# A change to a kernel

A Trainium2 kernel in raw Bass. Each change is traced through the code before it is run; then its result is given, and at the end why.

## The inputs

From the reference program:

~~~python
kernel_name = 'mk_vit_tower_d2_tok_img768_r4_24424e'
~~~

The reference program's inputs, by name, type and shape:

~~~text
x: float32 [64, 3, 64, 64]
L0_tok_ln_gamma: float32 [3840]
L0_tok_ln_beta: float32 [3840]
L0_tok_w: float32 [3840, 192]
L0_tok_b: float32 [192]
L0_attn_w_qkv: float32 [192, 576]
L0_attn_b_qkv: float32 [576]
L0_attn_scale: float32 [12]
L0_attn_w_proj: float32 [192, 192]
L0_attn_b_proj: float32 [192]
L0_ffn_gumbel_weights: float32 [3]
L0_ffn_n1l_g: float32 [192]
L0_ffn_n1l_b: float32 [192]
L0_ffn_n1s_g: float32 [192]
L0_ffn_n1s_b: float32 [192]
L0_ffn_w_qkv: float32 [192, 576]
L0_ffn_w_proj: float32 [192, 192]
L0_ffn_b_proj: float32 [192]
L0_ffn_n2l_g: float32 [192]
L0_ffn_n2l_b: float32 [192]
L0_ffn_n2s_g: float32 [192]
L0_ffn_n2s_b: float32 [192]
L0_ffn_w_fc1: float32 [192, 768]
L0_ffn_b_fc1: float32 [768]
L0_ffn_w_fc2: float32 [768, 192]
L0_ffn_b_fc2: float32 [192]
L1_attn_W_attn: float32 [576, 192]
L1_attn_W_out: float32 [192, 192]
L1_attn_lambda_q1: float32 [8]
L1_attn_lambda_k1: float32 [8]
L1_attn_lambda_q2: float32 [8]
L1_attn_lambda_k2: float32 [8]
L1_ffn_Wg: float32 [192, 4]
L1_ffn_bg: float32 [4]
L1_ffn_We: float32 [4, 192, 8]
L1_ffn_be: float32 [4, 8]
L1_ffn_W1: float32 [4, 8, 192, 768]
L1_ffn_b1: float32 [4, 8, 768]
L1_ffn_W2: float32 [4, 8, 768, 192]
L1_ffn_b2: float32 [4, 8, 192]
~~~

## The kernel

This version passes the check below. Parts that the changes do not touch are left out, as marked.

~~~python
from contextlib import ExitStack
import numpy as np
import concourse.bass as bass
from concourse import mybir
from concourse.alu_op_type import AluOpType as ALU
ACT = mybir.ActivationFunctionType
F32 = mybir.dt.float32
U32 = mybir.dt.uint32
I32 = mybir.dt.int32
AX_X = mybir.AxisListType.X
P = 128
B, NCH, IMG, PATCH = 64, 3, 64, 16
SIDE = IMG // PATCH
NTOK = SIDE * SIDE
TOK = B * NTOK
T = TOK // P
TB = P // NTOK
QUAD = 32
QB = QUAD // NTOK
D = 192
HC = D // 2
H, HH, HD = 12, 6, 16
HALF = TOK // 2
IB = B // 2
HID = 768
MC = HID // P
NSH = 5
NF = NCH * ((PATCH + 2) ** 2 - 4)
FC, FP = 8, NF // 8
NPATCH = PATCH * PATCH * NSH * NCH
KEEP = (D, D // 2, D // 3)
G, E, KG, KE = 4, 8, 2, 4
NE = G * E
EPS_LN, EPS_GATE = 1e-5, 1e-6
LAMBDA_INIT = 0.8 - 0.6 * float(np.exp(-0.3 * 12))
KSEL = KG * KE
SLOTS = TOK + P
META = 1 + NE
ROWN = D + META
GROUPS = ((0, 4), (4, 8))
NEG = -1.0e30
def tower_order():
    def attn(L, lo, hi):
        return [("av", L, s) for s in range(lo, hi)]
    def last(lo, hi):
        return [("D", "D", s) for s in range(lo, hi)]
    return (
        [("tok", "T", 0), ("ln", "A", 0), ("xT", "A", 0), ("tok", "T", 1), ("qk", "A", 0), ("ln", "A", 1), ("V", "A", 0),
         ("front", "A", 0), ("xT", "A", 1), ("qk", "A", 1), ("V", "A", 1), ("gumbel", "B", 0), ("back", "A", 0)]
        + attn("A", 0, 2) + [("front", "A", 1)] + attn("A", 2, 3) + [("back", "A", 1)] + attn("A", 3, 7)
        + [("ln", "z", 0)] + attn("A", 7, 8) + [("ln", "B", 0)] + attn("A", 8, 9) + [("xT", "B", 0), ("qk", "B", 0)]
        + attn("A", 9, T + 3) + [("V", "B", 0), ("front", "B", 0), ("ln", "z", 1), ("ln", "B", 1), ("back", "B", 0), ("xT", "B", 1), ("qk", "B", 1)]
        + attn("B", 0, 2) + [("V", "B", 1), ("front", "B", 1)] + attn("B", 2, 3) + [("back", "B", 1)] + attn("B", 3, 7)
        + [("ln", "M", 0)] + attn("B", 7, 8) + [("lambda", "D", 0)] + attn("B", 8, 9) + [("xT", "M", 0), ("fc1", "M", 0)]
# ... lines 55 to 57 left out
def pixel_layout():
    order = [(c, i, j) for c in range(NCH) for i in range(-1, PATCH + 1) for j in range(-1, PATCH + 1)
             if not (i in (-1, PATCH) and j in (-1, PATCH))]
    moves = [(0, 0), (0, -1), (0, 1), (-1, 0), (1, 0)]
    rows = np.full((NSH, NF), -1, np.int64)
    for f, (c, i, j) in enumerate(order):
        for v, (di, dj) in enumerate(moves):
            pi, pj = i - di, j - dj
            if 0 <= pi < PATCH and 0 <= pj < PATCH:
                rows[v, f] = (pi * PATCH + pj) * NSH * NCH + v * NCH + c
    return order, rows
def repeat(ap, axis, n):
    ap = ap.unsqueeze(axis)
    shape = list(ap.shape)
    shape[axis] = n
    return ap.broadcast_to(shape)
def vit_tower(nc, a, out):
    ctx = ExitStack()
    with ctx:
        def sb(name, shape, dtype=F32):
            return ctx.enter_context(nc.sbuf_tensor(name, shape, dtype))
        dispatch = nc.dram_tensor("dispatch", (NE * SLOTS, ROWN), F32, kind="Internal").ap()
        summed = nc.dram_tensor("summed", (TOK + P, D), F32, kind="Internal").ap()
        sems = {}
        def sem(name):
            if name not in sems:
                sems[name] = ctx.enter_context(nc.semaphore(name))
            return sems[name]
        ident = sb("ident", [P, P])
        ones = sb("ones", [P, P])
        blockmask = sb("blockmask", [P, QB])
        headmask = sb("headmask", [HC, HH])
        selfmask = sb("selfmask", [HC, NTOK])
        tri = sb("tri", [P, E * E])
        cnt = sb("cnt", [FP, FC])
        gamma5 = sb("gamma5", [FP, NSH, FC])
        beta5 = sb("beta5", [FP, NSH, FC])
        minus_half = sb("minus_half", [P, T])
        rows_sb = sb("rows_sb", [1, 2048])
        cols_sb = sb("cols_sb", [HC, 24])
        b1_sb = sb("b1_sb", [P, MC])
        gum = sb("gum", [P, 5])
        lamv = sb("lamv", [P, 4, 8])
        lam = sb("lam", [P, 8])
        headfac = sb("headfac", [P, 2, H])
        wab = sb("wab", [HC, 2 * 2 * 3 * D])
        weights = {L: wab[:, n * 6 * D:(n + 1) * 6 * D].rearrange("p (k n) -> p k n", k=2) for n, L in enumerate("AB")}
        weights["D"] = sb("wqkvD", [HC, 2, 3 * D])
        wout = {L: sb(f"wout{L}", [HC, 2, D]) for L in "ABDS"}
        w1 = sb("w1", [HC, 2, HID])
        w2 = sb("w2", [P, MC, D])
        w2small = sb("w2small", [P, MC * sum(KEEP)])
        w2s = [w2small[:, MC * sum(KEEP[:i]):MC * sum(KEEP[:i + 1])].rearrange("p (m n) -> p m n", m=MC) for i in range(3)]
        mo_w1 = [w1, wab[:, 0:2 * HID].rearrange("p (k m) -> p k m", k=2)]
        mo_w2 = [w2, w2small[:, 0:MC * D].rearrange("p (m d) -> p m d", m=MC)]
        mo_b1 = [sb(f"mo_b1{u}", [P, MC]) for u in range(2)]
        slot1 = sb("slot1", [P, NE])
        prefix = sb("prefix", [P, P])
        steps = sb("steps", [P, T - 1])
        slots_u = sb("slots_u", [P, T, KSEL], U32)
        starts = sb("starts", [P, NE + 1], I32)
        counts = sb("counts", [P, NE], I32)
# ... lines 120 to 125 left out
        v_space = sb("v_space", [P, T * D + FC])
        V = v_space[:, 0:T * D].rearrange("p (t d) -> p t d", t=T)
        xT = sb("xT", [HC, 2, TOK])
        osb = sb("osb", [P, 2, D])
        oT = sb("oT", [HC, 2, 2, P])
        stats = sb("stats", [P, T, 6])
        mv = sb("mv", [P, T, 2])
        rstd = sb("rstd", [P, T])
        numbers = sb("numbers", [P, T + 1])
        tokst = sb("tokst", [P, T, 4])
        tmpt = sb("tmpt", [P, 2, D])
        colsum = sb("colsum", [P, D])
        cbias = sb("cbias", [P, D])
        smx = sb("smx", [HC, 2, IB])
        ssum = sb("ssum", [HC, 2, IB])
        srec = sb("srec", [HC, 2, IB])
        arena = sb("arena", [P, 24320])
        at = [0]
        def view(parts, n):
            v = arena[0:parts, at[0]:at[0] + n]
            at[0] += n
            return v
        xf = view(FP, FC * TOK).rearrange("p (c t) -> p c t", c=FC)
        xsq = view(FP, FC * TOK).rearrange("p (c t) -> p c t", c=FC)
        w5 = view(FP, NSH * FC * D).rearrange("p (c v n) -> p c v n", c=FC, v=NSH)
        weff = v_space[0:FP, :].rearrange("p (c n) -> p c n", c=FC)
        foldsum = z[0:FP, 0, :]
        betasum = z[0:FP, 1:1 + NSH, :]
        betaprod = xn[0:FP, 0:NSH, :]
        at[0] = 0
        qbd = [view(HC, IB * HC).rearrange("p (b h i) -> p b h i", b=IB, h=HH) for _ in range(4)]
        prob = view(HC, 2 * B * NTOK).rearrange("p (f n x) -> p f n x", f=2, n=2)
        ptbd = [view(P, H * QUAD).rearrange("p (h b i) -> p h b i", h=H, b=QB) for _ in range(2)]
        qk = view(HC, 4 * TOK).rearrange("p (o n x) -> p o n x", o=4, n=2)
        at[0] = 0
        qkD = view(P, T * 2 * D).rearrange("p (t n) -> p t n", t=T)
        prodS = [view(P, H * H * HD) for _ in range(2)]
        prodV = [view(P, H * H * HD) for _ in range(2)]
        scD = [view(P, 2 * H * H) for _ in range(3)]
        mxD = [view(P, 2 * H) for _ in range(3)]
        peff = [view(P, H * H) for _ in range(2)]
        oD = [view(P, D) for _ in range(2)]
        at[0] = 0
        hT_large = view(P, MC * HALF).rearrange("p (m t) -> p m t", m=MC)
        at[0] = 3072 + 4 * 2304 + 3 * 288 + 3 * 24 + 2 * 144 + 2 * 192
        hT = [view(P, MC * HALF).rearrange("p (m t) -> p m t", m=MC) for _ in range(3)] + [hT_large]
        at[0] = 3072 + 4 * 2304 + 3 * 288 + 3 * 24 + 2 * 144 + 2 * 192
        cmpa = view(P, 4 * NE * E)
        cmpb = view(P, 4 * NE * E)
        gwork = view(P, 2 * 4 * (G + NE) + 4 * (1 + G))
        lgG = view(P, 4 * G).rearrange("p (r e) -> p r e", e=G)
        lgE = view(P, 4 * NE).rearrange("p (r e) -> p r e", e=E)
        sel = view(P, T * NE).rearrange("p (t e) -> p t e", t=T)
        earlier = view(P, (T + 1) * NE).rearrange("p (t e) -> p t e", t=T + 1)
        key = view(P, 4 * NE).rearrange("p (t e) -> p t e", t=4)
        top8 = view(P, T * KSEL).rearrange("p (t k) -> p t k", t=T)
        tiles_f = view(P, 3 * NE).rearrange("p (a e) -> p a e", a=3)
        tilecmp = view(P, NE * (T - 1)).rearrange("p (e k) -> p e k", e=NE)
        cT = view(NE, T * P).rearrange("p (t x) -> p t x", t=T)
        y = view(P, T * D).rearrange("p (t d) -> p t d", t=T)
        xrow = view(P, T * ROWN).rearrange("p (t n) -> p t n", t=T)
        padrow = view(P, ROWN)
        assert at[0] <= 24320
        at[0] = 0
        mo_hT = view(P, MC * P).rearrange("p (m t) -> p m t", m=MC)
        mo_x = view(P, ROWN)
        mo_xT = view(HC, 2 * P).rearrange("p (k t) -> p k t", k=2)
        mo_meta = view(P, 2 * META)
        mo_res = view(P, D)
        gparts = {}
        gat = 0
        for which, r_, n_ in (("G", 4, G), ("E", 4 * G, E)):
            for part, size in (("sel", r_ * n_), ("d", r_ * n_), ("mx", r_)):
                v = gwork[:, gat:gat + size]
                gparts[which, part] = v.rearrange("p (r e) -> p r e", e=n_) if part != "mx" else v
                gat += size
        def gview(which, part):
            return gparts[which, part]
        bank = [ctx.enter_context(nc.psum_tensor(f"bank{i}", [P, 512], F32)) for i in range(8)]
# ... lines 205 to 207 left out
        def use(b, *key):
            uses[key] = (b, used[b])
            used[b] += 1
        def claim(*key):
            b, k = uses[key]
            if k:
                nc.tensor.wait_ge(free[b], k)
            return bank[b]
        def filled(eng, *key):
            b, k = uses[key]
            eng.wait_ge(full[b], k + 1)
            return bank[b]
        def was_read(eng, *key):
            b, k = uses[key]
            eng.wait_ge(free[b], k + 1)
        def full_of(*key):
            return full[uses[key][0]]
        def free_of(*key):
            return free[uses[key][0]]
        ORDER = tower_order()
        def plan(step, L, n):
# ... lines 229 to 232 left out
            elif step == "xT":
                for k in range(2):
                    use(2 + k, L, "xT", n, k)
            elif step == "qk":
                for o in range(4):
                    use(4 + o % 2, L, "qk", n, o)
            elif step == "V":
                for t in tiles:
# ... lines 241 to 254 left out
            elif step == "fc1":
                for i in (3,) if n == 0 else (2, 1, 0):
                    for m in range(MC):
                        use(2 + m, "fc1", i, m)
            elif step == "fc2":
                for t in tiles:
                    use(t % 2, "fc2", t)
            elif step == "qkv":
                for t in tiles:
                    use(4 + t % 2, L, "qk", t)
                    use(t % 2, L, "V", t)
            elif step == "D":
# ... lines 267 to 284 left out
        def load(eng, lot, dst, src):
            lots[lot] = lots.get(lot, 0) + 16
            eng.dma_start(dst, src).then_inc(sem(f"in_{lot}"), 16)
        LOT = {"const": 16 * 12, "A": 16 * 2, "B": 16 * 2, "D": 16 * 2, "mlp": 16 * 2, "small": 16 * 7,
               "route": 16 * 2}
        def loaded(eng, lot):
            eng.wait_ge(sem(f"in_{lot}"), LOT[lot])
        halves = "(k p) n -> p k n"
        MAXT = KSEL * T + NE
        ACC0 = 16
        def load_expert(eng, u, e):
            one = bass.ds(e, 1)
            eng.dma_start(mo_w1[u][:], a["moe_w1"][one].rearrange("o (k p) n -> p (o k) n", p=HC)).then_inc(sem(f"in_expert{u}"), 16)
            eng.dma_start(mo_w2[u][:], a["moe_w2"][one].rearrange("o (m p) n -> p (o m) n", p=P)).then_inc(sem(f"in_expert{u}"), 16)
            eng.dma_start(mo_b1[u][:], a["moe_b1"][one].rearrange("o p m -> p (o m)")).then_inc(sem(f"in_expert{u}"), 16)
# ... lines 300 to 358 left out
        ROW = {"tokb": 0, "bqkvA": D, "boutA": 4 * D, "boutB": 5 * D, "b2": 6 * D, "route": 7 * D,
               "boutS": 7 * D + 64, "b2S": 8 * D + 64}
        COL = {"bqkA": 0, "n1l": 4, "n1s": 8, "n2l": 12, "n2s": 16, "scaleA": 20}
        def row(name, n=D):
            return rows_sb[0:1, ROW[name]:ROW[name] + n]
        @block.gpsimd
        def _(pool):
            step = [0]
            def link(ins):
                step[0] += 1
                ins.then_inc(sem("pool_step"), 1)
                pool.wait_ge(sem("pool_step"), step[0])
# ... lines 371 to 374 left out
            def fold_sums():
                loaded(pool, "const")
                for c in range(FC):
                    pool.wait_ge(sem(f"in_pixels{c}"), 32)
                    link(tt(out=betaprod if c else betasum, in0=w5[:, c], in1=repeat(beta5[:, :, c], 2, D), op=ALU.mult))
                    if c:
                        link(tt(out=betasum, in0=betasum, in1=betaprod, op=ALU.add))
                    pool.wait_ge(sem("weff"), c + 1)
                    ins = tt(out=foldsum, in0=foldsum, in1=weff[:, c, 0:D], op=ALU.add) if c else nc.gpsimd.tensor_copy(foldsum, weff[:, c, 0:D])
                    if c < FC - 1:
                        link(ins)
                ins.then_inc(sem("fold_summed"), 1)
            def tok_rstd(n):
                s = slice(4 * n, 4 * n + 4)
                pool.wait_ge(sem("tokvar"), n + 1)
                nc.gpsimd.tensor_tensor(out=tokst[:, s, 3:4].rearrange("p t o -> p (t o)"), in0=tokst[:, s, 2:3].rearrange("p t o -> p (t o)"), in1=minus_half[:, s],
                                        op=ALU.pow).then_inc(sem("tokrstd"), 1)
            def gumbel():
# ... lines 393 to 397 left out
                def times(dst, src, g, p0, p1):
                    link(nc.gpsimd.tensor_scalar(out=dst, in0=src, scalar1=gum[p0:p1, g:g + 1], scalar2=None, op0=ALU.mult))
# ... lines 400 to 406 left out
                for i in range(3):
                    nc.gpsimd.tensor_scalar(out=w2s[i][:], in0=w2[:, :, 0:KEEP[i]], scalar1=gum[:, i:i + 1], scalar2=None, op0=ALU.mult).then_inc(sem("small_weights"), 1)
            ln = [0]
            def ln_rstd(t0, t1):
                s = slice(t0, t1)
                ln[0] += 1
                pool.wait_ge(sem("ln_stats"), ln[0])
                link(nc.gpsimd.tensor_scalar(out=rstd[:, s], in0=mv[:, s, 1:2].rearrange("p t o -> p (t o)"), scalar1=EPS_LN, scalar2=None, op0=ALU.add))
                nc.gpsimd.tensor_tensor(out=rstd[:, s], in0=rstd[:, s], in1=minus_half[:, s], op=ALU.pow).then_inc(sem("ln_rstd"), 1)
            def weigh(t):
                pool.wait_ge(sem("D_probs"), t + 1)
                was_read(pool, "D", "V", t)
                if t >= 2:
                    pool.wait_ge(sem("D_rows"), t - 1)
                p = peff[t % 2].rearrange("p (a b) -> p a b", a=H)
                v = V[:, t, :].rearrange("p (b x) -> p x b", x=HD)
                nc.gpsimd.tensor_tensor(out=prodV[t % 2].rearrange("p (a x b) -> p a x b", a=H, x=HD), in0=repeat(p, 2, HD), in1=repeat(v, 1, H), op=ALU.mult).then_inc(sem("D_weighed"), 1)
            def scatter(g):
                if g == 0:
                    was_read(pool, "fc2", T - 1)
                    link(nc.gpsimd.memset(padrow, 0.0))
                    nc.gpsimd.tensor_copy(padrow[:, D:D + 1], numbers[:, T:T + 1]).then_inc(sem("pad_ready"), 1)
                    nc.gpsimd.tensor_copy(xrow[:, :, D:D + 1], numbers[:, 0:T].unsqueeze(2)).then_inc(sem("pad_ready"), 1)
                    pool.wait_ge(sem("pad_ready"), 2)
                pool.wait_ge(sem("slots_ready"), g + 1)
                for t in range(*GROUPS[g]):
                    for k in range(KSEL):
                        pool.indirect_dma_start(out=dispatch, out_offset=bass.IndirectOffsetOnAxis(ap=slots_u[:, t, k:k + 1], axis=0),
                                                in_=xrow[:, t, :], in_offset=None).then_inc(sem("dispatched"), 16)
            fold_sums()
            for step_name, L, n in ORDER:
# ... lines 438 to 453 left out
            pool.indirect_dma_start(out=summed, out_offset=bass.IndirectOffsetOnAxis(ap=number_u[:, 0:1], axis=0),
                                    in_=padrow[:, 0:D], in_offset=None, compute_op=ALU.add).then_inc(sem("accumulated"), 16)
            with pool.Fori(0, total) as i:
                pool.wait_ge(free[0], i + (moe_base[0] + 1))
                pool.sem_inc(sem("adding"), 1)
                pool.indirect_dma_start(out=summed, out_offset=bass.IndirectOffsetOnAxis(ap=number_u[:, 0:1], axis=0),
                                        in_=mo_res, in_offset=None, compute_op=ALU.add).then_inc(sem("accumulated"), 16)
        @block.scalar
        def _(act):
# ... lines 463 to 465 left out
            AFFINE = {"A": None, "B": (COL["n1l"], COL["n1s"]), "M": (COL["n2l"], COL["n2s"]), "D": None}
            def transposed(L, n):
                for k in range(2):
                    ps = filled(act, L, "xT", n, k)
                    dst = xT[:, k, n * HALF:(n + 1) * HALF]
                    if AFFINE[L]:
                        c = AFFINE[L][n] + k
                        ins = nc.scalar.activation(dst, ps[0:HC, :], ACT.Identity, scale=cols_sb[:, c:c + 1], bias=cols_sb[:, c + 2:c + 3])
                    else:
                        ins = nc.scalar.activation(dst, ps[0:HC, :], ACT.Copy)
                    ins.then_inc(free_of(L, "xT", n, k), 1)
            def route(g, t0, t1):
                for t in range(t0, t1):
                    ps = filled(act, "R", "xT", t)
                    nc.scalar.activation(xT[:, :, t * P:(t + 1) * P], ps[0:HC, 0:2 * P].rearrange("p (k x) -> p k x", k=2), ACT.Copy).then_inc(free_of("R", "xT", t), 1)
                act.wait_ge(sem("gate_shifted"), 2 * g + 1)
                nc.scalar.activation(gview("G", "d"), gview("G", "d"), ACT.Exp).then_inc(sem("gate_exp"), 1)
                act.wait_ge(sem("gate_shifted"), 2 * g + 2)
                nc.scalar.activation(gview("E", "d"), gview("E", "d"), ACT.Exp).then_inc(sem("gate_exp"), 1)
            def store_qk(L, n):
                for o in range(4):
                    ps = filled(act, L, "qk", n, o)
                    if L == "A":
                        ins = nc.scalar.activation(qk[:, o, n, :], ps[0:HC, :], ACT.Identity, bias=cols_sb[:, COL["bqkA"] + o:COL["bqkA"] + o + 1])
                    else:
                        ins = nc.scalar.activation(qk[:, o, n, :], ps[0:HC, :], ACT.Copy)
                    ins.then_inc(free_of(L, "qk", n, o), 1)
            def store_v(L, n):
                for t in range(4 * n, 4 * n + 4):
                    ps = filled(act, L, "V", t)
                    nc.scalar.activation(V[:, t, :], ps[:, 0:D], ACT.Copy).then_inc(free_of(L, "V", t), 1)
            def exps(L, n):
                for f in range(2):
                    if L == "A":
                        act.wait_ge(sem("A_shifted"), 2 * n + f + 1)
                    else:
                        was_read(act, L, "score", n, f)
                    p = prob[:, f, n, :]
                    nc.scalar.activation(p, p, ACT.Exp, scale={"A": 1.0, "B": HD ** -0.5}[L]).then_inc(sem(f"{L}_exp"), 1)
            def attend(L, t):
                if 0 <= t - 1 < T:
                    ps = filled(act, L, "AV", t - 1)
                    if t - 1 >= 2:
                        act.wait_ge(full_of(L, "oT", t - 3), uses[L, "oT", t - 3][1] + 1)
                    nc.scalar.activation(osb[:, (t - 1) % 2, :], ps[:, 0:D], ACT.Copy).then_inc(free_of(L, "AV", t - 1), 1)
                if 0 <= t - 2 < T:
                    ps = filled(act, L, "oT", t - 2)
                    if t - 2 >= 2:
                        act.wait_ge(full_of(L, "proj", t - 4), uses[L, "proj", t - 4][1] + 1)
                    nc.scalar.activation(oT[:, t % 2, :, :].rearrange("p k x -> p (k x)"), ps[0:HC, 0:2 * P], ACT.Copy).then_inc(free_of(L, "oT", t - 2), 1)
            def hidden(n):
                for i in (3,) if n == 0 else (2, 1, 0):
                    for m in range(MC):
                        ps = filled(act, "fc1", i, m)
                        nc.scalar.activation(hT[i][:, m, :], ps[:, :], ACT.Gelu, bias=b1_sb[:, m:m + 1]).then_inc(free_of("fc1", i, m), 1)
            def store_qkv(n):
                for t in range(4 * n, 4 * n + 4):
                    ps = filled(act, "D", "qk", t)
                    nc.scalar.activation(qkD[:, t, :], ps[:, 0:2 * D], ACT.Copy).then_inc(free_of("D", "qk", t), 1)
                    ps = filled(act, "D", "V", t)
                    nc.scalar.activation(V[:, t, :], ps[:, 0:D], ACT.Copy).then_inc(free_of("D", "V", t), 1)
            def attend_heads(t):
                if t < T:
                    act.wait_ge(sem("D_shifted"), t + 1)
                    nc.scalar.activation(scD[t % 3], scD[t % 3], ACT.Exp, scale=(HD // 2) ** -0.5).then_inc(sem("D_exp"), 1)
                if 0 <= t - 3 < T:
                    q = t - 3
                    ps = filled(act, "D", "oT", q)
                    if q >= 2:
                        act.wait_ge(full_of("D", "proj", q - 2), uses["D", "proj", q - 2][1] + 1)
                    nc.scalar.activation(oT[:, q % 2, :, :].rearrange("p k x -> p (k x)"), ps[0:HC, 0:2 * P], ACT.Copy).then_inc(free_of("D", "oT", q), 1)
# ... lines 537 to 560 left out
            def expert(u, e, reload):
# ... lines 562 to 566 left out
                with act.Fori(first, end) as i:
                    act.wait_ge(full[0], i + moe_base[0])
                    for m in range(MC):
                        act.wait_ge(full[2 + m], i + (moe_base[2 + m] + 1))
                        nc.scalar.activation(mo_hT[:, m, :], bank[2 + m][:, 0:P], ACT.Gelu, bias=mo_b1[u][:, m:m + 1]).then_inc(free[2 + m], 1)
# ... lines 572 to 574 left out
            with act.Fori(0, NE // 2 - 1) as pair:
                for u in range(2):
                    expert(u, pair * 2 + u, True)
            for u in range(2):
                expert(u, NE - 2 + u, False)
        @block.vector
        def _(dve):
            step = [0]
            def link(ins):
                step[0] += 1
                ins.then_inc(sem("dve_step"), 1)
                dve.wait_ge(sem("dve_step"), step[0])
# ... lines 587 to 589 left out
            for c in range(FC):
                dve.wait_ge(sem(f"in_pixels{c}"), 32)
                link(ts(out=weff[:, c, 0:D], in0=w5[:, c, 0, :], scalar1=gamma5[:, 0, c:c + 1], scalar2=None, op0=ALU.mult))
                for v in range(1, NSH):
                    ins = stt(out=weff[:, c, 0:D], in0=w5[:, c, v, :], scalar=gamma5[:, v, c:c + 1], in1=weff[:, c, 0:D], op0=ALU.mult, op1=ALU.add)
# ... lines 595 to 597 left out
            def tokenize(n):
# ... lines 599 to 609 left out
                link(tt(out=tokst[:, s, 2:3], in0=tokst[:, s, 1:2], in1=tokst[:, s, 2:3], op=ALU.subtract))
                ts(out=tokst[:, s, 2:3], in0=tokst[:, s, 2:3], scalar1=EPS_LN, scalar2=None, op0=ALU.add).then_inc(sem("tokvar"), 1)
                dve.wait_ge(sem("tokrstd"), n + 1)
                link(ts(out=tokst[:, s, 3:4], in0=tokst[:, s, 3:4], scalar1=-1.0, scalar2=None, op0=ALU.mult))
                for t in range(4 * n, 4 * n + 5):
                    if t < 4 * n + 4:
# ... lines 616 to 618 left out
                        q = t - 1
                        was_read(dve, "tok", q)
                        link(stt(out=h[:, q, :], in0=tmpt[:, q % 2, :], scalar=tokst[:, q, 3:4], in1=cbias[:], op0=ALU.mult, op1=ALU.add))
            ln = [0]
            def ln_stats(src, t0, t1):
                for t in range(t0, t1):
                    ins = nc.vector.bn_stats(out=stats[:, t, :], in_=src[:, t, :])
                link(ins)
                for t in range(t0, t1):
                    ins = nc.vector.bn_aggr(out=mv[:, t, :], in_=stats[:, t, :])
                ins.then_inc(sem("ln_stats"), 1)
                ln[0] += 1
                dve.wait_ge(sem("ln_rstd"), ln[0])
            STREAMS = {"A": (h, xn), "z": (h, z), "B": (z, xn), "M": (z, xn), "D": (h, xn)}
            def layernorm(L, n):
                src, dst = STREAMS[L]
                if L == "z":
                    was_read(dve, "A", "proj", 4 * n + 2)
                    was_read(dve, "A", "proj", 4 * n + 3)
                elif L == "B":
                    dve.wait_ge(sem("normed_z"), 4 * n + 4)
                elif L == "M":
                    was_read(dve, "B", "proj", 4 * n + 2)
                    was_read(dve, "B", "proj", 4 * n + 3)
                ln_stats(src, 4 * n, 4 * n + 4)
                for t in range(4 * n, 4 * n + 4):
                    ts(out=dst[:, t, :], in0=src[:, t, :], scalar1=mv[:, t, 0:1], scalar2=rstd[:, t:t + 1],
                       op0=ALU.subtract, op1=ALU.mult).then_inc(sem(f"normed_{L}"), 1)
            def spread(L, n, f):
                was_read(dve, L, "qk", n, f)
                for hh in range(HH):
                    ins = ts(out=qbd[2 * n + f][:, :, hh, :], in0=qk[:, f, n, :].rearrange("p (b i) -> p b i", i=NTOK),
                             scalar1=headmask[:, hh:hh + 1], scalar2=None, op0=ALU.mult)
                ins.then_inc(sem(f"{L}_spread"), 1)
            def softmax_front(L, n, f):
                ps = filled(dve, L, "score", n, f)
                sc = ps[0:HC, :].rearrange("p (b j) -> p b j", j=NTOK)
                p = prob[:, f, n, :].rearrange("p (b j) -> p b j", j=NTOK)
                if L == "A":
                    stt(out=p, in0=sc, scalar=cols_sb[:, COL["scaleA"] + f:COL["scaleA"] + f + 1], in1=repeat(selfmask[:], 1, IB), op0=ALU.mult, op1=ALU.add).then_inc(free_of(L, "score", n, f), 1)
                    was_read(dve, L, "score", n, f)
                    sc = p
                link(nc.vector.reduce_max(smx[:, f, :], sc, AX_X))
                tt(out=p, in0=sc, in1=repeat(smx[:, f, :], 2, NTOK), op=ALU.subtract).then_inc(sem("A_shifted") if L == "A" else free_of(L, "score", n, f), 1)
            def softmax_back(L, n, f):
                p = prob[:, f, n, :].rearrange("p (b j) -> p b j", j=NTOK)
                dve.wait_ge(sem(f"{L}_exp"), 2 * n + f + 1)
                link(nc.vector.reduce_sum(ssum[:, f, :], p, AX_X))
                link(nc.vector.reciprocal(srec[:, f, :], ssum[:, f, :]))
                tt(out=p, in0=p, in1=repeat(srec[:, f, :], 2, NTOK), op=ALU.mult).then_inc(sem(f"{L}_probs"), 1)
            def attend(L, t):
                res = {"A": h, "B": z}[L]
                if t < T:
                    ps = filled(dve, L, "PT", t)
                    if t >= 2:
                        dve.wait_ge(full_of(L, "AV", t - 2), uses[L, "AV", t - 2][1] + 1)
                    src = ps[:, 0:D].rearrange("p (h i) -> p h i", i=NTOK)
                    tt(out=ptbd[t % 2], in0=repeat(src, 2, QB),
                       in1=repeat(repeat(blockmask[:], 1, H), 3, NTOK), op=ALU.mult).then_inc(free_of(L, "PT", t), 1)
                if t >= 3:
                    ps = filled(dve, L, "proj", t - 3)
                    tt(out=res[:, t - 3, :], in0=ps[:, 0:D], in1=res[:, t - 3, :], op=ALU.add).then_inc(free_of(L, "proj", t - 3), 1)
            def add_ffn(n):
                for t in range(4 * n, 4 * n + 5):
                    if t < 4 * n + 4:
                        ps = filled(dve, "fc2", t)
                        tt(out=z[:, t, :], in0=ps[:, 0:D], in1=z[:, t, :], op=ALU.add).then_inc(free_of("fc2", t), 1)
                    if t > 4 * n:
                        q = t - 1
                        was_read(dve, "fc2", q)
                        ins = tt(out=h[:, q, :], in0=z[:, q, :], in1=h[:, q, :], op=ALU.add)
                link(ins)
            def find_lambda():
# ... lines 692 to 699 left out
                link(tt(out=lam[:, 4:5], in0=lam[:, 3:4], in1=lam[:, 2:3], op=ALU.subtract))
                link(ts(out=lam[:, 5:6], in0=lam[:, 4:5], scalar1=LAMBDA_INIT, scalar2=None, op0=ALU.subtract))
                link(ts(out=lam[:, 7:8], in0=lam[:, 5:6], scalar1=1.0 - LAMBDA_INIT, scalar2=None, op0=ALU.mult))
                link(nc.vector.memset(headfac[:], 1.0))
                link(ts(out=headfac[:, 1, :], in0=headfac[:, 1, :], scalar1=lam[:, 7:8], scalar2=None, op0=ALU.mult))
                link(ts(out=headfac[:, 0, :], in0=headfac[:, 0, :], scalar1=1.0 - LAMBDA_INIT, scalar2=None, op0=ALU.mult))
            def top_gates(which, lg, R, n, k, order):
                a4 = cmpa[:, 0:R * n * n].rearrange("p (r a b) -> p r a b", a=n, b=n)
# ... lines 708 to 715 left out
                link(nc.vector.reduce_sum(chosen, a4, AX_X))
                link(ts(out=chosen, in0=chosen, scalar1=float(k), scalar2=None, op0=ALU.is_lt))
                link(nc.vector.reduce_max(mx, lg, AX_X))
                tt(out=d, in0=lg, in1=repeat(mx, 2, n), op=ALU.subtract).then_inc(sem("gate_shifted"), 1)
# ... lines 720 to 725 left out
            def route(g, t0, t1):
                R = t1 - t0
# ... lines 728 to 760 left out
                link(ins)
                ts(out=slots_u[:, t0:t1, :], in0=top8[:, t0:t1, :], scalar1=1.0, scalar2=None, op0=ALU.subtract).then_inc(sem("slots_ready"), 1)
                for t in range(t0, t1):
                    ps = filled(dve, "cT", t)
# ... lines 765 to 796 left out
                    nc.vector.reduce_sum(oD[q % 2], prodV[q % 2].rearrange("p (y x) -> p y x", x=H), AX_X).then_inc(sem("D_rows"), 1)
# ... lines 798 to 831 left out
            link(nc.vector.reduce_sum(tiles_f[:, 1, :], tilecmp, AX_X))
            link(ts(out=tiles_f[:, 1, :], in0=tiles_f[:, 1, :], scalar1=1.0, scalar2=None, op0=ALU.add))
            link(nc.vector.tensor_tensor_scan(out=tiles_f[:, 2, :], data0=ones[:, 0:NE], data1=tiles_f[:, 1, :], initial=0.0, op0=ALU.mult, op1=ALU.add))
            link(nc.vector.tensor_copy(starts[:, 1:NE + 1], tiles_f[:, 2, :]))
# ... lines 836 to 840 left out
            def take_rows(i):
                dve.wait_ge(full[1], i + (moe_base[1] + 1))
                nc.vector.tensor_copy(mo_xT.rearrange("p k t -> p (k t)"), bank[1][0:HC, 0:2 * P]).then_inc(free[1], 1)
                if not isinstance(i, int):
                    dve.wait_ge(free[0], i + (moe_base[0] - 1))
                nc.vector.tensor_copy(mo_meta[:, bass.ds(i % 2 * META, META)], mo_x[:, D:ROWN]).then_inc(sem("rows_free"), 1)
            take_rows(0)
            with dve.Fori(0, NE) as e:
                first = dve.value_load(starts[0:1, bass.ds(e, 1)], min_val=0, max_val=MAXT - 1)
                end = dve.value_load(starts[0:1, bass.ds(e + 1, 1)], min_val=1, max_val=MAXT)
                with dve.Fori(first, end) as i:
# ... lines 852 to 856 left out
                    dve.wait_ge(full[0], i + (moe_base[0] + 1))
                    ts(out=mo_res, in0=bank[0][:, 0:D], scalar1=mo_meta[:, bass.ds(meta + e + 1, 1)], scalar2=None, op0=ALU.mult).then_inc(free[0], 1)
        @block.tensor
        def _(pe):
            mm = nc.tensor.matmul
            pe.wait_ge(sem("ones_set"), 2)
            loaded(pe, "const")
            def tokenize():
                pe.wait_ge(sem("means_column"), 1)
                for c in range(FC):
                    pe.wait_ge(sem("weff"), c + 1)
                    for t in range(T):
                        ps = claim("tok", t) if c == 0 else bank[t]
                        mm(ps[:, 0:D + 1], xf[:, c, t * P:(t + 1) * P], weff[:, c, :], start=(c == 0), stop=(c == FC - 1))
                    if c == FC - 1:
                        pe.wait_ge(sem("fold_summed"), 1)
                        loaded(pe, "small")
                        for v in range(NSH):
                            mm(bank[0][:, 256:256 + D], ones[0:FP, :], betasum[:, v, :], start=False, stop=False, skip_group_check=True)
                        mm(bank[0][:, 256:256 + D], ones[0:1, :], row("tokb"), start=False, stop=True, skip_group_check=True)
                        mm(bank[1][:, 256:256 + D], ones[0:FP, :], foldsum, start=False, stop=True, skip_group_check=True)
                    pe.wait_ge(sem("squares"), c + 1)
                    for t in range(T):
                        ins = mm(bank[t][:, D + 1:D + 2], xsq[:, c, t * P:(t + 1) * P], cnt[:, c:c + 1], start=False, stop=(c == FC - 1), skip_group_check=True)
                        if c == FC - 1:
                            ins.then_inc(full_of("tok", t), 1)
            def transposes(L, n):
                for k in range(2):
                    ps = claim(L, "xT", n, k)
                    for j in range(4):
                        t = 4 * n + j
                        if k == 0:
                            pe.wait_ge(sem(f"normed_{L}"), t + 1)
                        ins = nc.tensor.transpose(ps[0:HC, j * P:(j + 1) * P], xn[:, t, k * HC:(k + 1) * HC], ident[:])
                    ins.then_inc(full_of(L, "xT", n, k), 1)
            def queries_keys(L, n):
                W = weights[L]
                loaded(pe, L)
                for k in range(2):
                    was_read(pe, L, "xT", n, k)
                for o in range(4):
                    ps = claim(L, "qk", n, o)
                    for k in range(2):
                        ins = mm(ps[0:HC, :], W[:, k, o * HC:(o + 1) * HC], xT[:, k, n * HALF:(n + 1) * HALF], start=(k == 0), stop=(k == 1))
                    ins.then_inc(full_of(L, "qk", n, o), 1)
            def values(L, n):
                W = weights[L]
                for t in range(4 * n, 4 * n + 4):
                    ps = claim(L, "V", t)
                    for k in range(2):
                        ins = mm(ps[:, 0:D], xT[:, k, t * P:(t + 1) * P], W[:, k, 2 * D:3 * D], start=(k == 0), stop=(k == 1 and L != "A"))
                    if L == "A":
                        ins = mm(ps[:, 0:D], ones[0:1, :], rows_sb[0:1, ROW["bqkvA"] + 2 * D:ROW["bqkvA"] + 3 * D], start=False, stop=True)
                    ins.then_inc(full_of(L, "V", t), 1)
            def scores(L, n):
                for f in range(2):
                    pe.wait_ge(sem(f"{L}_spread"), 2 * n + f + 1)
                    was_read(pe, L, "qk", n, 2 + f)
                    ps = claim(L, "score", n, f)
                    for b in range(IB):
                        ins = mm(ps[0:HC, b * NTOK:(b + 1) * NTOK], qbd[2 * n + f][:, b, :, :].rearrange("p h i -> p (h i)"),
                                 qk[:, 2 + f, n, b * NTOK:(b + 1) * NTOK], start=True, stop=True)
                    ins.then_inc(full_of(L, "score", n, f), 1)
            def attend(L, t):
                if t < T:
                    n = t // 4
                    pe.wait_ge(sem(f"{L}_probs"), 2 * n + 2)
                    ps = claim(L, "PT", t)
                    for f in range(2):
                        ins = nc.tensor.transpose(ps[:, f * HC:(f + 1) * HC], prob[:, f, n, (t % 4) * P:(t % 4 + 1) * P], ident[0:HC, 0:HC])
                    ins.then_inc(full_of(L, "PT", t), 1)
                if 0 <= t - 1 < T:
                    q = t - 1
                    was_read(pe, L, "PT", q)
                    was_read(pe, L, "V", q)
                    ps = claim(L, "AV", q)
                    for hh in range(H):
                        for r in range(0, P, QUAD):
                            ins = mm(ps[r:r + QUAD, hh * HD:(hh + 1) * HD], ptbd[q % 2][r:r + QUAD, hh, :, :].rearrange("p b i -> p (b i)"),
                                     V[r:r + QUAD, q, hh * HD:(hh + 1) * HD], start=True, stop=True)
                    ins.then_inc(full_of(L, "AV", q), 1)
                if 0 <= t - 2 < T:
                    q = t - 2
                    was_read(pe, L, "AV", q)
                    ps = claim(L, "oT", q)
                    for k in range(2):
                        ins = nc.tensor.transpose(ps[0:HC, k * P:(k + 1) * P], osb[:, q % 2, k * HC:(k + 1) * HC], ident[:])
                    ins.then_inc(full_of(L, "oT", q), 1)
                if 0 <= t - 3 < T:
                    q = t - 3
                    was_read(pe, L, "oT", q)
                    ps = claim(L, "proj", q)
                    wo = wout["S"] if L == "B" and q >= T // 2 else wout[L]
                    if L == "B" and q == T // 2:
                        pe.wait_ge(sem("small_weights"), 3)
                    for k in range(2):
                        mm(ps[:, 0:D], oT[:, q % 2, k, :], wo[:, k, :], start=(k == 0), stop=False)
                    mm(ps[:, 0:D], ones[0:1, :], row("boutA" if L == "A" else "boutB" if q < T // 2 else "boutS"), start=False, stop=True).then_inc(full_of(L, "proj", q), 1)
            def hidden(n):
                for k in range(2):
                    was_read(pe, "M", "xT", n, k)
                if n == 0:
                    loaded(pe, "mlp")
                    for m in range(MC):
                        ps = claim("fc1", 3, m)
                        for k in range(2):
                            ins = mm(ps[:, :], w1[:, k, m * P:(m + 1) * P], xT[:, k, 0:HALF], start=(k == 0), stop=(k == 1))
                        ins.then_inc(full_of("fc1", 3, m), 1)
                else:
                    for i, p0, p1, k in ((2, 0, KEEP[2], 0), (1, KEEP[2], KEEP[1], 0), (0, 0, HC, 1)):
                        for m in range(MC):
                            ps = claim("fc1", i, m)
                            mm(ps[:, :], w1[p0:p1, k, m * P:(m + 1) * P], xT[p0:p1, k, HALF:TOK], start=(i == 2), stop=True, skip_group_check=(i != 2)).then_inc(full_of("fc1", i, m), 1)
            def ffn_out(n):
                for t in range(4 * n, 4 * n + 4):
                    ps = claim("fc2", t)
                    col = slice((t % 4) * P, (t % 4 + 1) * P)
                    if n == 0:
                        for m in range(MC):
                            was_read(pe, "fc1", 3, m)
                            mm(ps[:, 0:D], hT[3][:, m, col], w2[:, m, :], start=(m == 0), stop=False)
                        mm(ps[:, 0:D], ones[0:1, :], row("b2"), start=False, stop=True).then_inc(full_of("fc2", t), 1)
                    else:
                        mm(ps[:, 0:D], ones[0:1, :], row("b2S"), start=True, stop=False)
                        for i in (2, 1, 0):
                            for m in range(MC):
                                was_read(pe, "fc1", i, m)
                                ins = mm(ps[:, 0:KEEP[i]], hT[i][:, m, col], w2s[i][:, m, :], start=False, stop=(i == 0 and m == MC - 1))
                        ins.then_inc(full_of("fc2", t), 1)
            def queries_keys_values(n):
                loaded(pe, "D")
                W = weights["D"]
                for k in range(2):
                    was_read(pe, "D", "xT", n, k)
                for t in range(4 * n, 4 * n + 4):
                    for name, c0, c1 in (("qk", 0, 2 * D), ("V", 2 * D, 3 * D)):
                        ps = claim("D", name, t)
                        for k in range(2):
                            ins = mm(ps[:, 0:c1 - c0], xT[:, k, t * P:(t + 1) * P], W[:, k, c0:c1], start=(k == 0), stop=(k == 1))
                        ins.then_inc(full_of("D", name, t), 1)
            def attend_heads(t):
                if 0 <= t - 3 < T:
                    q = t - 3
                    pe.wait_ge(sem("D_rows"), q + 1)
# ... lines 1001 to 1004 left out
                if 0 <= t - 4 < T:
# ... lines 1006 to 1008 left out
                    for k in range(2):
                        ins = mm(ps[:, 0:D], oT[:, q % 2, k, :], wout["D"][:, k, :], start=(k == 0), stop=(k == 1))
                    ins.then_inc(full_of("D", "proj", q), 1)
            def route(g, t0, t1):
# ... lines 1013 to 1018 left out
                for t in range(t0, t1):
                    was_read(pe, "R", "xT", t)
                    ps = claim("logit", t)
                    for k in range(2):
                        mm(ps[:, 0:G + NE], xT[:, k, t * P:(t + 1) * P], wr[:, k, :], start=(k == 0), stop=False)
                    mm(ps[:, 0:G + NE], ones[0:1, :], row("route", G + NE), start=False, stop=True).then_inc(full_of("logit", t), 1)
                pe.wait_ge(sem("chosen"), g + 1)
                ps = claim("place", g)
                mm(ps[:, 0:(t1 - t0) * NE], ones[:], earlier[:, t0:t1, :], start=True, stop=False)
                mm(ps[:, 0:(t1 - t0) * NE], prefix[:], sel[:, t0:t1, :], start=False, stop=True).then_inc(full_of("place", g), 1)
                for t in range(t0, t1):
                    ps = claim("cT", t)
                    nc.tensor.transpose(ps[0:NE, 0:P], xrow[:, t, D + 1:ROWN], ident[:]).then_inc(full_of("cT", t), 1)
                    was_read(pe, "cT", t)
                    ps = claim("y0", t)
                    mm(ps[:, 0:D], cT[:, t, :], b2all[:], start=True, stop=True).then_inc(full_of("y0", t), 1)
            for step_name, L, n in ORDER:
                if step_name == "tok" and n == 0:
                    tokenize()
                elif step_name == "xT":
                    transposes(L, n)
                elif step_name == "qk":
                    queries_keys(L, n)
                elif step_name == "V":
# ... lines 1043 to 1057 left out
            ps = claim("counts")
            mm(ps[:, 0:NE], ones[:], earlier[:, T, :], start=True, stop=True).then_inc(full_of("counts"), 1)
            def transpose_rows(i):
                pe.wait_ge(sem("rows_in"), i * 16 + 16)
                for k in range(2):
                    ins = nc.tensor.transpose(bank[1][0:HC, k * P:(k + 1) * P], mo_x[:, k * HC:(k + 1) * HC], ident[:])
                ins.then_inc(full[1], 1)
# ... lines 1065 to 1067 left out
            def expert(u, e):
# ... lines 1069 to 1073 left out
                with pe.Fori(first, end) as i:
                    pe.wait_ge(free[1], i + (moe_base[1] + 1))
                    for m in range(MC):
                        pe.wait_ge(free[2 + m], i + moe_base[2 + m])
                        for k in range(2):
                            ins = mm(bank[2 + m][:, 0:P], mo_w1[u][:, k, m * P:(m + 1) * P], mo_xT[:, k, :], start=(k == 0), stop=(k == 1))
                        ins.then_inc(full[2 + m], 1)
                    transpose_rows(i + 1)
                    pe.wait_ge(free[0], i + moe_base[0])
                    for m in range(MC):
                        pe.wait_ge(free[2 + m], i + (moe_base[2 + m] + 1))
                        ins = mm(bank[0][:, 0:D], mo_hT[:, m, :], mo_w2[u][:, m, :], start=(m == 0), stop=(m == MC - 1))
                    ins.then_inc(full[0], 1)
            with pe.Fori(0, NE // 2) as pair:
# ... lines 1088 to 1091 left out
def kernel(**inputs):
    import concourse.bacc as bacc
    from concourse.bass_utils import run_bass_kernel_spmd
    f32 = np.float32
    i = {k: np.asarray(v) for k, v in inputs.items()}
    order, rows = pixel_layout()
    padded = np.pad(i["x"], ((0, 0), (0, 0), (1, 1), (1, 1)))
    xf = np.empty((NF, B, SIDE, SIDE), f32)
    for f, (c, r, w) in enumerate(order):
        xf[f] = padded[:, c, r + 1:r + 1 + IMG:PATCH, w + 1:w + 1 + IMG:PATCH][:, :SIDE, :SIDE]
    xf = xf.reshape(FC, FP, TOK)
    def by_shift(a):
        a = np.concatenate([a, np.zeros((1,) + a.shape[1:], a.dtype)])
        return a[rows]
    w5 = by_shift(i["L0_tok_w"]).reshape(NSH, FC, FP, D).transpose(1, 2, 0, 3)
    arr = {
        "xf": xf, "w5": w5,
        "gamma5": by_shift(i["L0_tok_ln_gamma"]).reshape(NSH, FC, FP).transpose(2, 0, 1),
        "beta5": by_shift(i["L0_tok_ln_beta"]).reshape(NSH, FC, FP).transpose(2, 0, 1),
        "cnt": ((rows >= 0).sum(0) / NPATCH).astype(f32).reshape(FC, FP).T,
        "ident": np.eye(P, dtype=f32),
        "blockmask": (np.arange(P)[:, None] // NTOK % QB == np.arange(QB)[None, :]).astype(f32),
        "wqkvA": i["L0_attn_w_qkv"], "woutA": i["L0_attn_w_proj"],
        "wqkvB": i["L0_ffn_w_qkv"], "woutB": i["L0_ffn_w_proj"],
        "wqkvD": i["L1_attn_W_attn"].T, "woutD": i["L1_attn_W_out"].T,
        "gum": i["L0_ffn_gumbel_weights"].reshape(1, 3),
        "lamv": np.stack([i["L1_attn_lambda_q1"], i["L1_attn_lambda_k1"], i["L1_attn_lambda_q2"], i["L1_attn_lambda_k2"]])[None],
        "b1": i["L0_ffn_b_fc1"].reshape(MC, P).T, "w1": i["L0_ffn_w_fc1"], "w2": i["L0_ffn_w_fc2"],
        "wr": np.concatenate([i["L1_ffn_Wg"], i["L1_ffn_We"].transpose(1, 0, 2).reshape(D, NE)], 1),
        "moe_w1": i["L1_ffn_W1"].reshape(NE, D, HID), "moe_b1": i["L1_ffn_b1"].reshape(NE, MC, P).transpose(0, 2, 1),
        "moe_w2": i["L1_ffn_W2"].reshape(NE, HID, D), "moe_b2": i["L1_ffn_b2"].reshape(NE, D),
    }
    c = np.arange(HC)
    arr["headmask"] = (c[:, None] // HD == np.arange(HH)[None, :]).astype(f32)
    j = np.arange(NTOK)
    arr["selfmask"] = np.where((c % NTOK)[:, None] == j[None, :], np.where(j > 0, NEG, 0.0)[None, :], 0.0).astype(f32)
    arr["numbers"] = (np.arange(T + 1)[None, :] * P + np.arange(P)[:, None]).astype(f32)
    arr["slot1"] = np.tile((np.arange(NE) * SLOTS + 1.0).astype(f32)[None], (P, 1))
    arr["prefix"] = (np.arange(P)[:, None] < np.arange(P)[None, :]).astype(f32)
    arr["steps"] = np.tile((np.arange(1, T) * P).astype(f32)[None], (P, 1))
    arr["tri"] = np.tile((np.arange(E)[None, :] < np.arange(E)[:, None]).astype(f32).reshape(1, E * E), (P, 1))
    rowv = np.zeros((1, 2048), f32)
    pieces = [i["L0_tok_b"], i["L0_attn_b_qkv"], i["L0_attn_b_proj"], i["L0_ffn_b_proj"], i["L0_ffn_b_fc2"],
              i["L1_ffn_bg"], i["L1_ffn_be"].reshape(NE)]
    n = 0
    for p in pieces:
        rowv[0, n:n + p.size] = p
        n += p.size
    arr["rows"] = rowv
    colv = np.zeros((HC, 24), f32)
    colv[:, 0:4] = i["L0_attn_b_qkv"][:4 * HC].reshape(4, HC).T
    for at, name in ((4, "n1l"), (8, "n1s"), (12, "n2l"), (16, "n2s")):
        colv[:, at:at + 2] = i[f"L0_ffn_{name}_g"].reshape(2, HC).T
        colv[:, at + 2:at + 4] = i[f"L0_ffn_{name}_b"].reshape(2, HC).T
    colv[:, 20:22] = np.repeat(i["L0_attn_scale"], NTOK).reshape(2, HC).T
    arr["cols"] = colv
    nc = bacc.Bacc("TRN2", target_bir_lowering=False, num_devices=1)
    arrays = {f"in_{k}_dram": np.ascontiguousarray(v) for k, v in arr.items()}
    aps = {k: nc.dram_tensor(f"in_{k}_dram", arrays[f"in_{k}_dram"].shape, F32, kind="ExternalInput").ap() for k in arr}
    out = nc.dram_tensor("out_0_dram", (TOK, D), F32, kind="ExternalOutput").ap()
    vit_tower(nc, aps, out)
    r = run_bass_kernel_spmd(nc, [arrays], core_ids=[0])
    return r.results[0]["out_0_dram"].reshape(B, NTOK, D)
~~~

## The check

Each version is built for the chip and then run in the instruction-level simulator with its race detector on. The run must end, and the outputs must be finite and agree with the reference within bounds. A version can fail by a data race, a semaphore race, a deadlock, NaN or inf, wrong values, a read of memory that it has not written, or a refusal by the build. The simulator fills memory that was never written with NaN and refuses most reads of bytes that still belong to an earlier tile. The race detector takes semaphore waits and drains, with what follows from them, as order. Queue order serves between TensorE's matmuls and transposes, except in the row-tile case below; on another engine it does not order a compute instruction's write after an earlier compute instruction's read, whatever the distance. It also counts as data races, when nothing orders them, two engines on one PSUM bank and 32-partition quadrant, reads included; two matmuls from different row tiles of one tiling mode into one bank and quadrant; and two Pool instructions in which different Q7 cores both read or both write the same 16 partitions, the cores being counted from each operand's start partition. A wait on an engine's compute instruction covers its earlier compute instructions. Most reads of SBUF or PSUM bytes last written under another tensor's name are refused, padding included.

## Change 1, to the kernel above

~~~diff
--- before.py
+++ after.py
@@ -15,11 +15,12 @@
 TOK = B * NTOK
 T = TOK // P
 TB = P // NTOK
-QUAD = 32
-QB = QUAD // NTOK
 D = 192
 HC = D // 2
 H, HH, HD = 12, 6, 16
+QUAD = 32
+QB = QUAD // NTOK
+QH = QUAD // HD
 HALF = TOK // 2
 IB = B // 2
 HID = 768
@@ -86,7 +87,7 @@
         ident = sb("ident", [P, P])
         ones = sb("ones", [P, P])
         blockmask = sb("blockmask", [P, QB])
-        headmask = sb("headmask", [HC, HH])
+        headmask = sb("headmask", [HC, QH])
         selfmask = sb("selfmask", [HC, NTOK])
         tri = sb("tri", [P, E * E])
         cnt = sb("cnt", [FP, FC])
@@ -153,10 +154,12 @@
         betasum = z[0:FP, 1:1 + NSH, :]
         betaprod = xn[0:FP, 0:NSH, :]
         at[0] = 0
-        qbd = [view(HC, IB * HC).rearrange("p (b h i) -> p b h i", b=IB, h=HH) for _ in range(4)]
+        hT_large = view(P, MC * HALF).rearrange("p (m t) -> p m t", m=MC)
+        qbd = [view(HC, IB * QUAD).rearrange("p (b h i) -> p b h i", b=IB, h=QH) for _ in range(4)]
         prob = view(HC, 2 * B * NTOK).rearrange("p (f n x) -> p f n x", f=2, n=2)
         ptbd = [view(P, H * QUAD).rearrange("p (h b i) -> p h b i", h=H, b=QB) for _ in range(2)]
         qk = view(HC, 4 * TOK).rearrange("p (o n x) -> p o n x", o=4, n=2)
+        behind_attention = at[0]
         at[0] = 0
         qkD = view(P, T * 2 * D).rearrange("p (t n) -> p t n", t=T)
         prodS = [view(P, H * H * HD) for _ in range(2)]
@@ -165,11 +168,10 @@
         mxD = [view(P, 2 * H) for _ in range(3)]
         peff = [view(P, H * H) for _ in range(2)]
         oD = [view(P, D) for _ in range(2)]
-        at[0] = 0
-        hT_large = view(P, MC * HALF).rearrange("p (m t) -> p m t", m=MC)
-        at[0] = 3072 + 4 * 2304 + 3 * 288 + 3 * 24 + 2 * 144 + 2 * 192
+        behind_heads = at[0]
+        at[0] = max(behind_heads, behind_attention)
         hT = [view(P, MC * HALF).rearrange("p (m t) -> p m t", m=MC) for _ in range(3)] + [hT_large]
-        at[0] = 3072 + 4 * 2304 + 3 * 288 + 3 * 24 + 2 * 144 + 2 * 192
+        at[0] = behind_heads
         cmpa = view(P, 4 * NE * E)
         cmpb = view(P, 4 * NE * E)
         gwork = view(P, 2 * 4 * (G + NE) + 4 * (1 + G))
@@ -646,7 +648,7 @@
                        op0=ALU.subtract, op1=ALU.mult).then_inc(sem(f"normed_{L}"), 1)
             def spread(L, n, f):
                 was_read(dve, L, "qk", n, f)
-                for hh in range(HH):
+                for hh in range(QH):
                     ins = ts(out=qbd[2 * n + f][:, :, hh, :], in0=qk[:, f, n, :].rearrange("p (b i) -> p b i", i=NTOK),
                              scalar1=headmask[:, hh:hh + 1], scalar2=None, op0=ALU.mult)
                 ins.then_inc(sem(f"{L}_spread"), 1)
@@ -914,8 +916,9 @@
                     was_read(pe, L, "qk", n, 2 + f)
                     ps = claim(L, "score", n, f)
                     for b in range(IB):
-                        ins = mm(ps[0:HC, b * NTOK:(b + 1) * NTOK], qbd[2 * n + f][:, b, :, :].rearrange("p h i -> p (h i)"),
-                                 qk[:, 2 + f, n, b * NTOK:(b + 1) * NTOK], start=True, stop=True)
+                        for r in range(0, HC, QUAD):
+                            ins = mm(ps[r:r + QUAD, b * NTOK:(b + 1) * NTOK], qbd[2 * n + f][r:r + QUAD, b, :, :].rearrange("p h i -> p (h i)"),
+                                     qk[r:r + QUAD, 2 + f, n, b * NTOK:(b + 1) * NTOK], start=True, stop=True)
                     ins.then_inc(full_of(L, "score", n, f), 1)
             def attend(L, t):
                 if t < T:
@@ -1122,7 +1125,7 @@
         "moe_w2": i["L1_ffn_W2"].reshape(NE, HID, D), "moe_b2": i["L1_ffn_b2"].reshape(NE, D),
     }
     c = np.arange(HC)
-    arr["headmask"] = (c[:, None] // HD == np.arange(HH)[None, :]).astype(f32)
+    arr["headmask"] = (c[:, None] // HD % QH == np.arange(QH)[None, :]).astype(f32)
     j = np.arange(NTOK)
     arr["selfmask"] = np.where((c % NTOK)[:, None] == j[None, :], np.where(j > 0, NEG, 0.0)[None, :], 0.0).astype(f32)
     arr["numbers"] = (np.arange(T + 1)[None, :] * P + np.arange(P)[:, None]).astype(f32)
~~~

### Trace

**1. The hunks.**
- Constants: `QUAD`, `QB` move below `H, HH, HD`; new `QH = QUAD // HD` = 2.
- `headmask`: [96, 6] becomes [96, 2].
- Arena: `hT_large` goes to offset 0, the attention views follow it, and each `qbd` shrinks from 32·96 to 32·32 elements. `behind_attention` is recorded.
- Arena: `behind_heads` replaces the literal sum. `hT[0..2]` start at the larger of the two.
- `spread`: 2 trips instead of 6, same semaphore.
- `scores`: three 32×32 matmuls per image instead of one 96×96; one increment.
- Host `headmask`: gains `% QH`.

**2. Constants.** QUAD=32, NTOK=16, HD=16 give QB=2 and QH=2. Nothing printed between the old and new places uses QUAD or QB. HH=6 remains defined.

**3. Arena offsets (fp32 elements).** hT_large 0–3072. qbd: four of 1024, 3072–7168. prob 2048, 7168–9216. ptbd 2·384, 9216–9984. qk 4096, 9984–14080.
Heads: qkD 0–3072, prodS 3072–7680, prodV 7680–12288, scD to 13152, mxD to 13224, peff to 13512, oD to 13896. The removed literal is 3072+9216+864+72+288+384 = 13896, so the routing views do not move. hT starts at 14080 and ends at 23296, below 24320. Routing ends with padrow at 22037. The space assert holds.

**4. Do the block-diagonal queries still give the right scores?** The mask has `c//16 % 2 == h`. Tile r=32 covers channels 32–63, heads 2 and 3. Channel 40 has 40//16=2, so column h=0; channel 50 has 3, so h=1. Output row r+h·16+i is 32+0+i for head 2 and 48+i for head 3, which equals the old hh·16+i. For r=0 the rows are heads 0 and 1; for r=64, heads 4 and 5. The terms dropped from the sum were zeros. For b=0 the columns are 0–15, for b=15 240–255, for b=31 496–511. All 96 rows × 512 columns are written before `softmax_front` reads `ps[0:HC, :]`.

**5. Operands.** `qbd[...][r:r+QUAD, b, :, :]` has h step 16 and i step 1, so it flattens to 32 contiguous columns. lhsT and rhs both start at partition r in {0,32,64}, and the output at PSUM partition r. The Trainium skill's TensorE page allows starts at 0/32/64/96 with row tile from the inputs and column tile from the output. K=32, M=32, N=16 are in range.

**6. Do row tiles meet in one bank and quadrant?** Row tile 0 writes only quadrant 0, tile 32 only quadrant 1, tile 64 only quadrant 2. Two different row tiles never share a quadrant, for any b. The bank's earlier user, perhaps a full-array matmul, is cut off by `claim`, which waits for `free[b]` at its plan count.

**7. start=True on each matmul.** Each clears the bits of its bank × quadrant. Every product is complete in one matmul over its own columns, so no partial sum depends on those bits; data written in earlier columns stays. The clearing is harmless.

**8. One increment on the last of 96 matmuls.** The last is b=31, r=64. The TensorE page says concurrent row and column tiles complete in program order, so `full` covers tiles 0 and 32 also. The count per (n, f) stays one, matching `filled`.

**9. Spread.** The two writes go to hh=0 and hh=1, filling both halves of each 32-column block, so no unwritten qbd is read. The increment is on the second; a wait on it covers the first. PE waits for 2n+f+1, the largest value being 4 for n=1, f=1. The consumer's `was_read(pe, L, "qk", n, 2+f)` is unchanged. For L=B, qbd is rewritten after layer A's scores were read by DVE through `filled`, so PE's reads are behind it.

**10. Attention views over token buffers.** xf is 0–8192, xsq 8192–16384, w5 16384–24064. qk now lies over xsq. ACT first writes qk after `filled` on qk A, a PE matmul issued after all `tokenize` matmuls. PE also waited for `squares`, `weff` and `fold_summed`, so the DVE and Pool reads of w5 and the production of xsq are included. qbd over xf is written by DVE after ACT freed qk. prob and ptbd come later still. Closed by the same chain.

**11. hT_large in layer B.** It is written at `("fc1", "M", 0)`, amid attention. Its range 0–3072 touches no attention view now. The earlier bytes are xf, whose readers finished before qk A. It still shares 0–3072 with qkD, as at the old offset; ACT's store_qkv waits on D's qk matmuls, which PE issues from D's normed rows. Those need `add_ffn`, whose `filled` waits come after fc2's reads.

**12. hT[0..2].** 14080–23296 is clear of attention. Its old contents are xsq and w5, already closed in step 10. Routing scratch at 13896–22037 overlaps it; `scatter` waits `was_read(pool, "fc2", T - 1)`, and DVE's own routing writes follow its fc2 reads, hence PE's last hT reads.

**13. Heads buffers over attention.** New pairs are prodS/prob, prodV/prob, ptbd and qk, and scD..oD/qk. Could D begin while B still uses them? Before fc1 M 0 the order has B steps through 8: PT of t=7 is at step 7, AV of q=7 at step 8. Remaining steps 9 and 10 do only oT and proj, which read osb and oT outside the arena. DVE reads B's proj results, which PE issued after every score, PT and AV. Pool writes prodV only after `D_probs` from DVE, so it inherits that. DVE's own prob writes reach PE by `B_probs` and return by `filled` on PT; ACT's exp is waited by `B_exp`. These give waits, not just DVE queue order. The rest of attend_heads and tower_order is left out.

**14. headmask load.** Its DMA line is left out; the device tensor and host array are both [96,2], and the lot count is not altered. Printed code reads only columns 0 and 1.

**15. Weighing.** No fault follows from the printed lines. The riskiest new access is the row-tiled score matmul into a shared bank; `ps[r:r + QUAD, ...]` paired with inputs `[r:r + QUAD]` keeps each row tile in its own quadrant. Second is prodV over ptbd and qk, closed by `pool.wait_ge(sem("D_probs"), t + 1)`. The forecast is a pass.

Verdict before the run: it passes the check (chance of passing: 92 in 100).

### Result

The version passed the check.

## Why change 1 passed

A near version failed with a data race:

~~~text
RaceCondition: Single-core race (core 0)
READ(arena) without proper synchronization with prior op WRITE(arena) which is Pool instruction #79, but this READ is only synchronized with Pool instructions through #78.
Prior Instruction I-414 :  PL Memset wait:S[bank1_free]>=23 out=[dt.float32@arena_set+7916:[[24320, 128], [1, 225]]] mode=Const constant=0  update:S[pool_step]++1
Current Instruction I-2119 : DVE TensorReduce wait:S[bank2_full]>=24 out=[dt.float32@arena_set+13512:[[24320, 128], [1, 192]]] in=[dt.float32@arena_set+7680:[[24320, 128], [12, 192], [1, 12]]] op=AluOpType.add axis=AxisListType.X  update:S[D_rows]++1
~~~

From that version to this one:

~~~diff
--- before.py
+++ after.py
@@ -169,5 +169,4 @@
         peff = [view(P, H * H) for _ in range(2)]
         oD = [view(P, D) for _ in range(2)]
-        at[0] = 0
         behind_heads = at[0]
         at[0] = max(behind_heads, behind_attention)
~~~

The arena line most easily broken is `behind_heads = at[0]`. It must be read while `at[0]` still holds the end of `oD`: 3072 + 4·2304 + 864 + 72 + 288 + 384 = 13896. `at[0] = behind_heads` then starts the routing views where the head buffers end, so `padrow` covers 21812 to 22037.

The near version has `at[0] = 0` just before, so `behind_heads` is 0 and `padrow` falls at 7916 to 8141. The message shows this: Pool memset I-414 writes `arena` from 7916, 225 long, while DVE reduce I-2119 reads 2304 elements from 7680, which is `prodV[0]`, into 13512, which is `oD[0]`. The `hT` views do not move, since `max(0, 14080)` is still 14080.

No wait orders the pair. `scatter(0)` waits for `was_read(pool, "fc2", T - 1)`, not for `D_rows`, and the message says the read is synchronized only through Pool #78 while the memset is #79. In this version those lines are unchanged; disjoint addresses protect them.

The deciding rule comes from the code and the message: routing scratch may be written while heads still run, so the two need separate bytes or a wait between them. The chip effect of the near version is not run.

The trace in hindsight. The forecast was right. Step 3 decided it: it recounts the removed literal as 13896 and finds that "the routing views do not move". All its offsets recount correctly, and `padrow` does end at 22037. It does not say why that start matters: the head buffers end at that very number and routing overlaps them in time.

Steps 11, 12 and 13 lean on the left-out part of `tower_order` for which routing, FFN and head steps follow which; step 13 says so, the others do not. The result settles for the simulator the doubts about row-tiled scores and the new overlaps with attention. It settles nothing about the chip.

To carry over. When literal arena offsets are replaced by a saved cursor such as `behind_heads = at[0]`, check the cursor's value on the line where it is saved, and check that views used by concurrently running stages stay disjoint.
